# A change to a kernel

A Trainium2 kernel in raw Bass. Each change is traced through the code before it is run; then its result is given, and at the end why.

## The inputs

The reference program's inputs, by name, type and shape:

~~~text
x: float32 [32, 128, 128]
cond_1024: float32 [32, 128]
L0_cond_W_z: float32 [128, 128]
L0_cond_U_z: float32 [128, 128]
L0_cond_C_z: float32 [128, 128]
L0_cond_b_z: float32 [128]
L0_cond_W_r: float32 [128, 128]
L0_cond_U_r: float32 [128, 128]
L0_cond_C_r: float32 [128, 128]
L0_cond_b_r: float32 [128]
L0_cond_W: float32 [128, 128]
L0_cond_U: float32 [128, 128]
L0_cond_C: float32 [128, 128]
L0_cond_b: float32 [128]
L0_attn_W_in: float32 [128, 648]
L0_attn_conv_w: float32 [384, 16]
L0_attn_conv_b: float32 [384]
L0_attn_dt_bias: float32 [8]
L0_attn_A_log: float32 [8]
L0_attn_D: float32 [8]
L0_attn_init_states: float32 [8, 32, 64]
L0_attn_norm_w: float32 [256]
L0_attn_W_out: float32 [256, 128]
L0_attn_W_nl: float32 [128, 128]
L0_attn_b_nl: float32 [128]
L0_cond2_WQ_w: float32 [128, 1024]
L0_cond2_WQ_b: float32 [1024]
L0_cond2_WK_w: float32 [128, 1024]
L0_cond2_WK_b: float32 [1024]
L0_cond2_WV_w: float32 [128, 1024]
L0_cond2_WV_b: float32 [1024]
L0_cond2_WO_w: float32 [1024, 128]
L0_cond2_WO_b: float32 [128]
L0_ffn_router_kernel_DE: float32 [128, 8]
L0_ffn_kernel_gating_EDF: float32 [8, 128, 256]
L0_ffn_kernel_up_EDF: float32 [8, 128, 256]
L0_ffn_kernel_down_EFD: float32 [8, 256, 128]
L1_cond_Wx: float32 [128, 512]
L1_cond_Wh: float32 [128, 512]
L1_cond_b: float32 [512]
L1_attn_wq: float32 [128, 128]
L1_attn_bq: float32 [128]
L1_attn_wk: float32 [128, 128]
L1_attn_bk: float32 [128]
L1_attn_wv: float32 [128, 128]
L1_attn_bv: float32 [128]
L1_attn_wo: float32 [128, 128]
L1_attn_bo: float32 [128]
L1_attn_rel_bias: float32 [32, 16]
L1_cond2_Wx: float32 [128, 512]
L1_cond2_Wh: float32 [128, 512]
L1_cond2_b: float32 [512]
L1_ffn_sw1: float32 [128, 256]
L1_ffn_sw2: float32 [128, 256]
L1_ffn_sw3: float32 [256, 128]
L1_ffn_ew1: float32 [8, 128, 256]
L1_ffn_ew2: float32 [8, 128, 256]
L1_ffn_ew3: float32 [8, 256, 128]
L1_ffn_rw: float32 [128, 8]
L1_ffn_rb: float32 [8]
~~~

## The kernel

This version passes the check below. Parts that the changes do not touch are left out, as marked.

~~~python
import concourse.bass as bass
from concourse import mybir
from contextlib import ExitStack
from itertools import chain
import struct
F32 = mybir.dt.float32
F32R = mybir.dt.float32r
BF16 = mybir.dt.bfloat16
ALU = mybir.AluOpType
ACT = mybir.ActivationFunctionType
AX = mybir.AxisListType
NB, T, D = 32, 128, 128
# ... lines 13 to 21 left out
    def inc(self, name, *key, by=1):
        self.value[name] = self.value.get(name, 0) + by
        if self.counting:
            self.place[(name, *key)] = self.value[name]
        return self.sem(name), by
    def dma(self, name, *key):
        return self.inc(name, *key, by=16)
    def at(self, name, *key):
        if self.counting:
            return self.sem(name), 1
        return self.sem(name), self.place[(name, *key)]
# ... lines 33 to 55 left out
def mm(e, out, lhsT, rhs, start, stop):
    return e.matmul(out, lhsT, rhs, start=start, stop=stop, skip_group_check=True)
# ... lines 58 to 63 left out
        last = mm(e, out[j:j + 32, o:o + 32], w[:, j:j + 32], h, False, True)
    return last
def act(e, out, in_, func, bias=0.0, scale=1.0):
    return e.activation(out, in_, func, bias=bias, scale=scale)
def stt(e, out, a, s, b, op0, op1):
    return e.scalar_tensor_tensor(out=out, in0=a, scalar=s, in1=b, op0=op0, op1=op1)
# ... lines 70 to 73 left out
def red(e, out, a, op):
    return e.tensor_reduce(out, a, axis=AX.X, op=op)
def sel(e, out, in_, op, fill, base, pattern, cm):
    return e.affine_select(out=out, in_=in_, compare_op=op, fill=fill, base=base, pattern=pattern, channel_multiplier=cm)
def col(v):
    return v.rearrange("(p o) -> p o", o=1)
def flat(t, un):
    return t[:, un[0]:un[0] + len(un), :].rearrange("p b t -> p (b t)")
UNITS = [list(range(i, i + 4)) for i in range(0, NB, 4)]
# ... lines 83 to 98 left out
        for engine in (k.tensor, k.scalar, k.vector, k.gpsimd, k.sync):
# ... lines 100 to 107 left out
class Kernel:
    def __init__(self, nc, ctx, I, out):
        self.nc, self.ctx, self.I, self.out = nc, ctx, I, out
        self.sig = Signals(nc, ctx)
        self.at, self.inc, self.dma = self.sig.at, self.sig.inc, self.sig.dma
        sb = self.sb
# ... lines 114 to 119 stand in the diff
        with nc.sbuf_tensor("work", [128, 74 * 256], F32) as self.work:
            pass
        self.wres = sb("wres", [128, 14, 768], F32R)
        sb("worktail", [128, 74 * 256 - 14 * 768])
        self.catt = sb("catt", [128, 36 * 256])
# ... lines 125 to 131 left out
    def sb(self, name, shape, dt=F32):
        return self.ctx.enter_context(self.nc.sbuf_tensor(name, shape, dt))
    def area(self, base, shape, dt=F32):
# ... lines 135 to 138 left out
        t, at = base
        assert at + words <= t.shape[1], (at, words, t.shape)
        base[1] = at + words
# ... lines 142 to 146 left out
        elif len(shape) == 4:
            v = v.rearrange("p (a b c) -> p a b c", b=shape[2], c=shape[3])
        return v
    def then(self, e, instruction, name, *key):
        instruction.then_inc(*self.inc(name, *key))
        e.wait_ge(*self.at(name, *key))
# ... lines 153 to 192 left out
    def lay_constants(self):
        sb = self.sb
        self.ident = sb("ident", [128, 128])
        self.identb = sb("identb", [128, 128], BF16)
        self.tri = sb("tri", [128, 128])
        self.triq = sb("triq", [128, 128])
        self.low = sb("low", [128, 128])
        self.ones = sb("ones", [128, 128])
# ... lines 201 to 207 stand in the diff
        self.xt = self.area([self.work, 0], [128, NB, D])
    def constants_pool(self, e):
        at, inc, then = self.at, self.inc, self.then
        then(e, e.memset(self.ident[:], 0.0), "const", "zero")
        then(e, sel(e, self.ident[:], self.ident[:], ALU.not_equal, 1.0, 0, [[-1, 128]], 1), "const", "ident")
        e.tensor_copy(self.identb[:], self.ident[:]).then_inc(*inc("const", "identb"))
        then(e, e.memset(self.ones[:], 1.0), "const", "ones")
        sel(e, self.tri[:], self.ones[:], ALU.is_ge, 0.0, 0, [[1, 128]], -1).then_inc(*inc("const", "tri"))
        sel(e, self.low[:], self.ones[:], ALU.is_gt, 0.0, 0, [[-1, 128]], 1).then_inc(*inc("const", "low"))
        e.wait_ge(*at("const", "tri"))
# ... lines 218 to 225 stand in the diff
            yield
            then(e, sel(e, self.selc[:], self.selc[:], ALU.not_equal, 1.0, -16 * part, [[-1, 16], [0, 64]], 1),
                 "const", "selc", part)
        yield
        then(e, e.memset(self.h3[:], 0.5), "const", "h30")
        sel(e, self.h3[:], self.h3[:], ALU.not_equal, 1.0, -2, [[0, 1]], 1).then_inc(*inc("const", "h3"))
        for x in range(8):
            yield
            e.memset(self.rev[:, x:x + 1], float(8 - x)).then_inc(*inc("const", "rev"))
# ... lines 235 to 237 left out
        I, dma = self.I, self.dma
# ... lines 239 to 250 left out
    def load_pe(self, e):
        at, inc = self.at, self.inc
        e.wait_ge(*at("ld.cond"))
        e.wait_ge(*at("const", "ident"))
        e.transpose(self.bank[0][:, 0:32], self.cond[:], self.ident[0:32, 0:32]).then_inc(*inc("condt"))
        for u in range(8):
            B = self.bank[2 + u % 4]
# ... lines 258 to 261 left out
            for j in range(4):
                last = e.transpose(B[:, j * 128:(j + 1) * 128], self.xt[:, 4 * u + j, :], self.ident[:])
            last.then_inc(*inc("xt", u))
    def load_act(self, e):
        at, inc = self.at, self.inc
# ... lines 267 to 269 left out
        act(e, self.condT[:], self.bank[0][:, 0:32], ACT.Copy).then_inc(*inc("condT", 1))
        act(e, self.condT2[:], self.bank[0][:, 0:32], ACT.Copy, scale=2.0).then_inc(*inc("condT", 2))
        for u in range(0, 8, 2):
            e.wait_ge(*at("xt", u))
            act(e, flat(self.X, UNITS[u]), self.bank[2 + u % 4][:], ACT.Copy).then_inc(*inc("xin.act", u))
    def load_dve(self, e):
        at, inc = self.at, self.inc
        for u in range(1, 8, 2):
            e.wait_ge(*at("xt", u))
            e.tensor_copy(flat(self.X, UNITS[u]), self.bank[2 + u % 4][:]).then_inc(*inc("xin.dve", u))
    def lay_gru(self):
        sb = self.sb
# ... lines 282 to 297 left out
    def gru_condition_pe(self, e, g, odd):
        BR, BZ = self.gru_banks(8 * g + odd)
        mm(e, BR[:, 0:256].rearrange("p (g s b) -> p g s b", g=2, s=4), self.ident[:],
           bc(self.gV[:, 1:3, :], 2, 4), True, False)
        mm(e, self.gru_parts(g, odd)[2], self.ident[:], bc(self.gV[:, 0, :], 1, 4), True, False)
    def gru_inputs_pe(self, e, g, odd):
        at = self.at
        xq = self.X[:, :, 8 * g + odd:8 * g + 8:2]
# ... lines 306 to 313 left out
    def gru_pe(self, e):
        at, inc, gw = self.at, self.inc, self.gw
# ... lines 316 to 323 left out
        e.wait_ge(*at("const", "identb"))
        for _ in self.gru_inputs_pe(e, 0, 0):
            pass
        for t in range(T):
# ... lines 328 to 333 left out
            if t == 0:
                for _ in self.gru_inputs_pe(e, 0, 1):
                    pass
# ... lines 337 to 351 left out
    def gru_warm_pe(self, e, t, n):
        B = self.gru_banks(t // 8 * 8 + 9 - t % 8 // 4)[1]
        for _ in range(n):
            mm(e, B[:, 128:512].rearrange("p (a c) -> p a c", a=3), self.identb[:], bc(self.identb[:], 1, 3), t < 4, True)
    def gru_condition_act(self, e, g, odd, bank):
        BR, BZ = self.gru_banks(8 * g + odd)
        if bank == "R":
            act(e, BR[:, 0:256].rearrange("p (g s b) -> p g s b", g=2, s=4), bc(self.gV[:, 1:3, :], 2, 4), ACT.Copy).then_inc(
                *self.inc("gru.c", g, odd, bank))
        else:
            act(e, self.gru_parts(g, odd)[2], bc(self.gV[:, 0, :], 1, 4), ACT.Copy).then_inc(*self.inc("gru.c", g, odd, bank))
    def gru_act(self, e):
        at, inc, th = self.at, self.inc, self.gth
# ... lines 365 to 380 left out
    def gru_dve(self, e):
        at, inc, gw, gb, th = self.at, self.inc, self.gw, self.gb, self.gth
# ... lines 383 to 392 left out
        for t in range(T):
# ... lines 394 to 396 left out
            stt(e, self.grh[:], th[:, 1, :], 1.0, hp, ALU.add, ALU.mult).then_inc(*inc("gru.rh", t))
            e.wait_ge(*at("gru.tz", t))
            stt(e, self.gq[:], th[:, 0, :], -1.0, hp, ALU.add, ALU.mult).then_inc(*inc("gru.q", t))
            e.wait_ge(*at("gru.hh", t))
            stt(e, self.gzh[:], th[:, 0, :], 1.0, self.ghh[:], ALU.add, ALU.mult).then_inc(*inc("gru.k", t))
# ... lines 402 to 404 left out
            stt(e, hn, self.gq[:], -0.5, self.gzh[:], ALU.mult, ALU.add).then_inc(*inc("gru.h", t))
            yield
    def gru_pool(self, e):
        at, inc = self.at, self.inc
# ... lines 409 to 415 left out
    def lay_mamba(self):
        sb = self.sb
# ... lines 418 to 432 left out
        ar = lambda *s, dt=F32: self.area(w, list(s), dt)
# ... lines 434 to 440 left out
        for wk in range(2):
# ... lines 442 to 445 left out
            self.mw.append(m)
    def mprep_load(self, e):
        I = self.I
# ... lines 449 to 456 left out
        for c in range(2):
            pairs.append((self.nw[:, c:c + 1], col(I["L0_attn_norm_w"][c * 128:c * 128 + 128])))
            for j in range(4):
                pairs.append((self.dcol[32 * j:32 * j + 32, c:c + 1],
# ... lines 461 to 466 left out
        for _ in range(T - 6):
# ... lines 468 to 472 left out
    def mprep_act(self, e):
        for _ in range(14):
# ... lines 475 to 477 left out
        for _ in range(T - 20):
            yield
        e.wait_ge(*self.at("mprep.h0"))
        act(e, self.h0T[:], self.bank[1][0:64, 0:256], ACT.Copy, scale=0.5).then_inc(*self.inc("mprep.act", "h0"))
    def mprep_dve(self, e):
        at, inc = self.at, self.inc
        for _ in range(8):
# ... lines 485 to 490 left out
        e.wait_ge(*at("const", "ident"))
# ... lines 492 to 502 left out
    def mdt_pe(self, e):
        at, B = self.at, self.bank[0]
# ... lines 505 to 511 left out
        for _ in range(12):
            yield
        e.wait_ge(*at("mdt.dve", "a"))
        e.wait_ge(*at("const", "tri"))
# ... lines 516 to 518 left out
        at = self.at
        e.wait_ge(*at("mdt.dve", "e"))
        act(e, self.q1, self.q1, ACT.Exp).then_inc(*self.inc("mdt.act", "e"))
        for _ in range(12):
# ... lines 523 to 526 left out
    def mdt_dve(self, e):
        at, then = self.at, self.then
# ... lines 529 to 532 left out
        stt(e, ex, x, -1.0, x, ALU.mult, ALU.min).then_inc(*self.inc("mdt.dve", "e"))
# ... lines 534 to 552 left out
    def conv_pe(self, e):
        at, inc = self.at, self.inc
# ... lines 555 to 558 left out
        for u in range(8):
            for c in range(3):
                X = self.XP[n % 3]
# ... lines 562 to 578 left out
    def conv_act(self, e):
        at, inc = self.at, self.inc
# ... lines 581 to 594 left out
        for u in range(8):
            for c in range(3):
# ... lines 597 to 604 left out
                act(e, self.XP[n % 3][:, :, 16:144], BI[:].rearrange("p (b t) -> p b t", b=4), ACT.Copy).then_inc(
# ... lines 606 to 612 left out
        for _ in range(4):
            yield
        tanh(n - 1)
    def conv_dve(self, e):
        at, inc = self.at, self.inc
        def silu(n):
# ... lines 619 to 621 left out
            if c < 2:
                stt(e, cv[:, c, :], th, 1.0, cv[:, c, :], ALU.add, ALU.mult).then_inc(*inc("conv.silu", n))
            else:
                if u >= 3:
                    e.wait_ge(*at(f"mw{(u - 3) % 2}.pe", "y", (u - 3) // 2 * 4 + 3))
                stt(e, C0[0:64, :], th[64:128, :], 1.0, cv[64:128, c, :], ALU.add, ALU.mult).then_inc(*inc("conv.silu", "C"))
                stt(e, cv[0:64, c, :], th[0:64, :], 1.0, cv[0:64, c, :], ALU.add, ALU.mult).then_inc(*inc("conv.silu", n))
        for _ in range(4):
            yield
        n = 0
        for u in range(8):
            for c in range(3):
                X, acc = self.XP[n % 3], self.cvb[u % 4][:, c, :].rearrange("p (b t) -> p b t", b=4)
# ... lines 635 to 638 left out
                for k in range(NT, 16):
                    if k > NT:
                        e.wait_ge(*at("conv.acc", n, k - 1))
                    stt(e, acc, X[:, :, 1 + k:129 + k], self.cw[:, c, k:k + 1], acc, ALU.mult, ALU.add).then_inc(
# ... lines 643 to 656 left out
        for _ in range(MAMBA_UNIT_TURNS[wk][i]):
            yield
    def mamba_pe(self, e, wk):
        at, inc = self.at, self.inc
        m, pe, dve, a = self.mw[wk], f"mw{wk}.pe", f"mw{wk}.dve", f"mw{wk}.act"
        B0, B1, B2 = self.bank[3 * wk:3 * wk + 3]
        def sums(n):
# ... lines 664 to 667 left out
            if n > 4 and n % 4 == 1:
                e.wait_ge(*at(dve, "X", n // 4 - 1))
# ... lines 670 to 687 left out
        for _ in range(MAMBA_DT_TURNS):
            yield
        e.wait_ge(*at("const", "low"))
# ... lines 691 to 697 left out
        for i in range(4):
# ... lines 699 to 705 left out
            for j in range(4):
                n = 4 * i + j
                t_ = slice(j * 128, j * 128 + 128)
# ... lines 709 to 714 left out
                elif i:
# ... lines 716 to 733 left out
            for h in range(2):
# ... lines 735 to 737 left out
                elif n < 15:
# ... lines 739 to 741 left out
                for j in (2 * h, 2 * h + 1):
                    for c in range(2):
                        last = e.transpose(B2[:, j % 2 * 256 + c * 128:j % 2 * 256 + c * 128 + 128],
                                           m["y4"][:, j, c * 128:c * 128 + 128], self.ident[:])
# ... lines 746 to 759 left out
    def mamba_act(self, e, wk):
        at, inc = self.at, self.inc
        m, pe, dve, me = self.mw[wk], f"mw{wk}.pe", f"mw{wk}.dve", f"mw{wk}.act"
        B0, B1, B2 = self.bank[3 * wk:3 * wk + 3]
        def decay(n):
# ... lines 765 to 767 left out
            for h in range(8):
                last = act(e, m["E"][n % 2][:, h, :], self.tri[:], ACT.Copy, scale=self.adt[:, b, h:h + 1])
            last.then_inc(*inc(me, "E", n))
        def exps(n):
            ef = m["E"][n % 2].rearrange("p h t -> p (h t)")
            for i, B in enumerate((B1, B2)):
                e.wait_ge(*at(pe, "lo", n, i))
                act(e, ef[:, 512 * i:512 * i + 512], B[:], ACT.Exp).then_inc(*inc(me, "ex", n, i))
# ... lines 776 to 788 left out
        for _ in range(MAMBA_DT_TURNS):
            yield
        e.wait_ge(*at("mdt.dve", "a"))
        e.wait_ge(*at("const", "tri"))
# ... lines 793 to 800 left out
        for i in range(4):
# ... lines 802 to 823 left out
            for h in range(2):
# ... lines 825 to 827 left out
                act(e, m["yT"][:, :, h * 256:h * 256 + 256].rearrange("p c (j t) -> p j c t", j=2),
                    B2[:].rearrange("p (j c t) -> p j c t", j=2, c=2), ACT.Copy).then_inc(*inc(me, "yT", i, h))
# ... lines 830 to 840 left out
    def mamba_dve(self, e, wk):
        at, inc, then = self.at, self.inc, self.then
        m, pe, me, a = self.mw[wk], f"mw{wk}.pe", f"mw{wk}.dve", f"mw{wk}.act"
        B0, B1, B2 = self.bank[3 * wk:3 * wk + 3]
        def gate(n):
            z = m["z"][n % 2]
            e.wait_ge(*at(a, "z", n))
            stt(e, z, z, 1.0, B1[:, 0:256], ALU.add, ALU.mult).then_inc(*inc(me, "zz", n))
        for _ in range(MAMBA_DT_TURNS + 4):
# ... lines 850 to 852 left out
        e.wait_ge(*at("const", "triq"))
        for i in range(4):
# ... lines 855 to 859 left out
            for j in range(4):
# ... lines 861 to 884 left out
                then(e, e.tensor_tensor(y, y, B0[:, 0:256], ALU.add), me, "y", n)
# ... lines 886 to 890 left out
            then(e, ts(e, m["ss"][:], m["ss"][:], 1 / 256, ALU.mult, 4e-5, ALU.add), me, "sm", i)
# ... lines 892 to 900 left out
            then(e, ts(e, m["tm"][:], m["tm"][:], 1.0, ALU.add), me, "t1", i)
# ... lines 902 to 908 left out
            stt(e, flat(self.X, ub), B1[:], self.bnl[:], flat(self.X, ub), ALU.add, ALU.add).then_inc(*inc(me, "X", i))
            yield
    def mamba_pool(self, e, wk):
        for i in range(4):
            ub = UNITS[wk + 2 * i]
            e.wait_ge(*self.at(f"mw{wk}.dve", "X", i))
            e.tensor_tensor(flat(self.X, ub), flat(self.X, ub), flat(self.G, ub), ALU.add).then_inc(
                *self.inc(f"mw{wk}.pool", "X", i))
# ... lines 917 to 919 left out
    def lay_cond2(self):
        sb = self.sb
        self.ckc = sb("ckc", [128, 2, 8])
# ... lines 923 to 925 left out
        ar = lambda *s, dt=F32: self.area(ca, list(s), dt)
        self.WQ, self.WK, self.WO = ar(128, 8, 128), ar(128, 8, 128), ar(128, 8, 128)
        self.Gak = ar(128, NB, 16)
        self.cak = ar(128, NB, 16)
# ... lines 930 to 936 left out
        self.bqb = self.area(w, [128, 8, 128])
        self.avt = self.area(w, [64, 8, 128])
        self.wqk = [[self.hr[2 * i + h] for h in range(2)] for i in range(2)]
        w = [self.work, 0]
# ... lines 941 to 947 stand in the diff
    def cond2_biases_load(self, e):
        I = self.I
        e.dma_start(self.bo[:], col(I["L0_cond2_WO_b"])).then_inc(*self.dma("ld.cb"))
        for c in range(8):
            for d, n in ((self.ckc[:, 0, :], "L0_cond2_WQ_b"), (self.ckc[:, 1, :], "L0_cond2_WK_b"),
                         (self.bv, "L0_cond2_WV_b")):
                e.dma_start(d[:, c:c + 1], col(I[n][c * 128:c * 128 + 128])).then_inc(*self.dma("ld.cb"))
    def mamba_end(self, e):
        for wk in range(2):
            e.wait_ge(*self.at(f"mw{wk}.pool", "X", 3))
    def mamba_first_end(self, e):
        e.wait_ge(*self.at("mw0.pool", "X", 3))
# ... lines 960 to 970 left out
    def cprep_sp(self, e):
        self.cprep_load(e, "sync")
        e.wait_ge(*self.at("cprep.act", "av", 1))
# ... lines 974 to 982 left out
    def cprep_pe(self, e):
        at, inc, bank = self.at, self.inc, self.bank
# ... lines 985 to 993 left out
        for g in range(2):
            for i in range(4):
                last = e.transpose(bank[6 + g][:, i * 128:i * 128 + 128], self.WQ[:, 4 * g + i, :], self.ident[:])
# ... lines 997 to 1001 left out
        for g in range(2):
# ... lines 1003 to 1006 left out
            last.then_inc(*inc("cprep.pe", "av", g))
# ... lines 1008 to 1013 left out
        last.then_inc(*inc("cprep.pe", "Gak"))
        e.wait_ge(*at("cprep.dve", "bqb"))
        e.wait_ge(*at("cprep.act", "av", 0))
# ... lines 1017 to 1019 left out
        last.then_inc(*inc("cprep.pe", "cak"))
        yield
    def cprep_act(self, e):
        at, inc = self.at, self.inc
# ... lines 1024 to 1026 left out
        for g in range(2):
            e.wait_ge(*at("cprep.pe", "wq", g))
            act(e, self.wqT[:, 4 * g:4 * g + 4, :].rearrange("p c m -> p (c m)"), self.bank[6 + g][:], ACT.Copy).then_inc(
                *inc("cprep.act", "wq", g))
        yield
        def split(i):
            for h in range(2):
                act(e, self.wqk[i][h][0][:], (self.WQ, self.WK)[i][:, 4 * h:4 * h + 4, :].rearrange("p c m -> p (c m)"),
                    ACT.Copy).then_inc(*inc("cprep.act", "w", i, h))
        split(0)
        yield
        for g in range(2):
            e.wait_ge(*at("cprep.pe", "av", g))
            act(e, self.avt[:, 4 * g:4 * g + 4, :].rearrange("p c m -> p (c m)"), self.bank[1 + g][0:64, :],
                ACT.Copy).then_inc(*inc("cprep.act", "av", g))
# ... lines 1042 to 1044 left out
    def cprep_end_act(self, e):
        self.mamba_end(e)
        for B, x, name in ((self.bank[0], self.Gak, "Gak"), (self.bank[1], self.cak, "cak")):
            e.wait_ge(*self.at("cprep.pe", name))
            act(e, x.rearrange("p b (c i) -> p c i b", c=8), B[:].rearrange("p (c i b) -> p c i b", c=8, i=2),
                ACT.Copy).then_inc(*self.inc("cprep.act", name))
    def cprep_dve(self, e):
        at, inc = self.at, self.inc
# ... lines 1053 to 1057 left out
        for i in range(2):
            r = slice(64 * i, 64 * i + 64)
            for d, o, b in ((self.akb, 0, self.ckc[:, 1, :]), (self.avb, 256, self.bv[:])):
                last = e.tensor_tensor(d[r, :, i, :], self.bank[0][r, o:o + 256].rearrange("p (c b) -> p c b", c=8),
                                       bc(b[r], 2, 32), ALU.add)
        last.then_inc(*inc("cprep.dve", "akv"))
        e.tensor_copy(self.bqb, bc(self.ckc[:, 0, :], 2, 128)).then_inc(*inc("cprep.dve", "bqb"))
# ... lines 1065 to 1076 left out
    def cond2_ring_free(self, e, wk, i, r):
# ... lines 1078 to 1082 left out
        if p < 16:
            name = ("cd%d.dve" % wk, "p", i, p // 2, 2) if p % 2 else ("cd%d.act" % wk, "k", i, p // 2)
        elif p < 19:
            name = ("cd%d.act" % wk, "AT", i, p - 16)
        else:
            name = ("cd%d.dve" % wk, "v", i, (p - 19) // 3, (p - 19) % 3)
        e.wait_ge(*self.at(*name))
    def cond2_att(self, wk, i, c):
        return self.at(f"cd{wk}.dve" if c in (3, 7) else f"cd{wk}.pool", "att", i, c)
    def cond2_pe(self, e, wk):
# ... lines 1093 to 1120 stand in the diff
                wq, wk_ = ([x[:, c % 4 * 128:c % 4 * 128 + 128] for x in w_[c // 4]] for w_ in self.wqk)
                self.cond2_ring_free(e, wk, i, 2 * c)
                mm3(e, Bk[:], wk_, [x[:] for x in xr], True, True).then_inc(*inc(pe, "k", i, c))
                self.cond2_ring_free(e, wk, i, 2 * c + 1)
                mm3(e, Bq[:], wq, [x[:] for x in xr], True, True).then_inc(*inc(pe, "q", i, c))
                yield
                yield
                if c:
# ... lines 1129 to 1141 stand in the diff
                self.cond2_ring_free(e, wk, i, 16 + j)
                Bt = self.cond2_ring(wk, 43 * i + 16 + j)[:].bitcast(BF16)
                for k in range(4):
                    last = e.transpose(Bt[0:48, k * 128:k * 128 + 128], Av[:, k, j, :, :].rearrange("p q h -> p (q h)"),
                                       self.identb[:])
# ... lines 1147 to 1151 left out
            for k, b in enumerate(un):
                last = mm(e, Bs[:, k * 128:k * 128 + 128], self.avo[:, b, :], self.a0[wk][:, k * 128:k * 128 + 128],
# ... lines 1154 to 1161 left out
            def wo(c):
                e.wait_ge(*self.cond2_att(wk, i, c))
                mm(e, Bs[:], self.WO[:, c, :], m["att"][c % 2], False, c == 7).then_inc(*inc(pe, "o", i, c))
# ... lines 1165 to 1172 left out
            for c in (6, 7):
                wo(c)
                yield
            yield
    def cond2_act(self, e, wk):
# ... lines 1178 to 1184 stand in the diff
        def split(i):
            if i:
                e.wait_ge(*at(pe, "q", i - 1, 7))
            act(e, self.gr[wk][0][:], flat(self.X, UNITS[wk + 2 * i]), ACT.Copy).then_inc(*inc(a, "x", i))
        split(0)
        for i in range(4):
            un = UNITS[wk + 2 * i]
            for c in range(8):
                Bk = self.cond2_ring(wk, 43 * i + 2 * c)
                e.wait_ge(*at(pe, "k", i, c))
                if i:
                    e.wait_ge(*at(dve, "v", i - 1, c, 2))
                act(e, m["KP"][:, c, :, 1:129], Bk[:].rearrange("p (b t) -> p b t", b=4), ACT.Identity,
                    bias=self.ckc[:, 1, c:c + 1]).then_inc(*inc(a, "k", i, c))
                yield
# ... lines 1200 to 1209 stand in the diff
            yield
            yield
            e.wait_ge(*at(pe, "a0", i))
            act(e, self.a0[wk], Bs[0:16, :], ACT.Copy).then_inc(*inc(a, "a0", i))
            for j in range(3):
# ... lines 1215 to 1218 left out
                if i == 0:
                    e.wait_ge(*at(f"cd{wk}.pool", "zero"))
                act(e, m["AT"][0:48, j, :], Bt[0:48, 0:512], ACT.Copy).then_inc(*inc(a, "AT", i, j))
# ... lines 1222 to 1227 left out
            act(e, flat(self.G, un), Bs[:], ACT.Identity, bias=self.bo[:]).then_inc(*inc(a, "G", i))
            yield
    def cond2_dve(self, e, wk):
        at, inc, then = self.at, self.inc, self.then
        m, pe, dve, a = self.cd[wk], f"cd{wk}.pe", f"cd{wk}.dve", f"cd{wk}.act"
        KP, pr, sc, R = m["KP"], m["pr"], m["sc"], m["R"]
        four = lambda x: x.rearrange("p (b t) -> p b t", b=4)
# ... lines 1235 to 1241 stand in the diff
            e.wait_ge(*at(a, "x", i))
            e.tensor_tensor(self.gr[wk][1][:], flat(self.X, UNITS[wk + 2 * i]), self.gr[wk][0][:].bitcast(F32),
                            ALU.subtract).then_inc(*inc(dve, "x", i))
        split(0)
        for i in range(4):
            un = UNITS[wk + 2 * i]
            def product(c, j):
                Bq, n = self.cond2_ring(wk, 43 * i + 2 * c + 1), 3 * c + j
# ... lines 1250 to 1260 stand in the diff
                    product(c - 1, 2)
                yield
                product(c, 0)
                yield
                product(c, 1)
                yield
# ... lines 1267 to 1275 stand in the diff
            e.wait_ge(*at(a, "e", i))
            then(e, red(e, m["sm"], sc, ALU.add), dve, "sum", i)
            then(e, e.reciprocal(m["sm"], m["sm"]), dve, "r", i)
            then(e, e.tensor_tensor(sc, sc, bc(m["sm"], 2, 4), ALU.mult), dve, "w", i)
            if i:
                e.wait_ge(*at(pe, "At", i - 1, 2))
            then(e, e.tensor_copy(Av[:, :, :, 0, :], S3), dve, "A0", i)
            then(e, e.tensor_tensor(R3, S3, Av[:, :, :, 0, :], ALU.subtract), dve, "R0", i)
            then(e, e.tensor_copy(Av[:, :, :, 1, :], R3), dve, "A1", i)
            then(e, e.tensor_tensor(R3, R3, Av[:, :, :, 1, :], ALU.subtract), dve, "R1", i)
            e.tensor_copy(Av[:, :, :, 2, :], R3).then_inc(*inc(dve, "A", i))
            yield
            yield
            for c in range(8):
                if c == 4 and i < 3:
                    split(i + 1)
                for j in range(3):
# ... lines 1293 to 1305 stand in the diff
                if c in (3, 7):
# ... lines 1307 to 1313 stand in the diff
            yield
    def cond2_pool(self, e, wk):
        at, inc = self.at, self.inc
        m, pe, dve = self.cd[wk], f"cd{wk}.pe", f"cd{wk}.dve"
        KP, pr = m["KP"], m["pr"]
        self.mamba_end(e)
        if wk:
            e.wait_ge(*at("cprep.act", "cak"))
            e.wait_ge(*at("cprep.avo"))
        e.memset(KP[:, :, :, 0:1], 0.0)
        e.memset(KP[:, :, :, 129:130], 0.0).then_inc(*inc(f"cd{wk}.pool"))
        e.memset(m["AT"], 0.0).then_inc(*inc(f"cd{wk}.pool", "zero"))
# ... lines 1326 to 1338 stand in the diff
                elif i:
                    e.wait_ge(*at(pe, "o", i - 1, c + 6))
                elif c == 0:
                    e.wait_ge(*at("cprep.avo"))
                e.tensor_tensor(av, u0, u1, ALU.add).then_inc(*inc(f"cd{wk}.pool", i, c))
                if c not in (3, 7):
                    e.wait_ge(*at(f"cd{wk}.pool", i, c))
                    e.wait_ge(*at(dve, "v", i, c, 2))
                    e.tensor_tensor(av, av, u2, ALU.add).then_inc(*inc(f"cd{wk}.pool", "att", i, c))
# ... lines 1348 to 1351 left out
    def lay_moe(self):
        sb = self.sb
# ... lines 1354 to 1356 left out
        ar = lambda *s, dt=F32: self.area(w, list(s), dt)
# ... lines 1358 to 1367 left out
        ar = lambda *s, dt=F32: self.area(c, list(s), dt)
        R = self.rt = {"pr": ar(128, 28, 8)}
# ... lines 1370 to 1377 left out
        sb = self.sb
# ... lines 1379 to 1387 left out
    def lind_pool(self, e):
        then = self.then
        e.memset(self.b3[:], 0.0).then_inc(*self.inc("const", "b3"))
        then(e, e.memset(self.lind[:], 0.0), "const", "lind0")
        for base in (0, 32, 64):
            yield
            then(e, sel(e, self.lind[:], self.lind[:], ALU.not_equal, 1.0, -base, [[0, 4], [-1, 4], [0, 32]], 1),
                 "const", "lind", base)
# ... lines 1396 to 1407 left out
    def route_parts(self, li, u):
        o = 0 if li or u < 1 else 4 * (u - 1)
        return slice(o, o + 4)
# ... lines 1411 to 1416 left out
    def cond2_end(self, e):
        for wk in range(2):
            e.wait_ge(*self.at(f"cd{wk}.act", "G", 3))
    def weight_load(self, e, li, x):
        I = self.I
# ... lines 1422 to 1428 left out
    def lstm_load(self, e, li):
        I, n = self.I, ("L1_cond", "L1_cond2")[li]
        wx, wh = (I[n + x].rearrange("k (g e) -> k g e", g=4) for x in ("_Wx", "_Wh"))
        b = I[n + "_b"].rearrange("(g e) -> g e", g=4)
        for to, of in ((slice(0, 2), slice(0, 2)), (slice(2, 3), slice(3, 4)), (slice(3, 4), slice(2, 3))):
# ... lines 1434 to 1437 left out
        I = self.I
# ... lines 1439 to 1444 left out
        at, dma, E = self.at, self.dma, 8 + li
# ... lines 1446 to 1483 left out
        inc, lw = self.inc, self.lw
# ... lines 1485 to 1491 left out
    def lstm_prep_dve(self, e, li):
        at, inc, then = self.at, self.inc, self.then
        b3, b4, r4, q4 = self.b3, self.b4, self.r4, self.q4
        e.wait_ge(*at("ld.lstm", li))
        e.wait_ge(*at("const", "h3"))
        e.wait_ge(*at("const", "b3"))
# ... lines 1498 to 1506 left out
    def lstm_inputs_pe(self, e, li, q):
        B, BO = self.lstm_banks(q)
        B3, B1 = (x.rearrange("p (s g b) -> p s g b", s=4, b=32) for x in (B[:, 0:384], BO[:, 0:128]))
        xq = self.X[:, :, 4 * q:4 * q + 4]
# ... lines 1511 to 1520 left out
    def lstm_step_pe(self, e, li, t):
        at, inc = self.at, self.inc
        if t == 0:
# ... lines 1524 to 1529 left out
            for _ in self.lstm_inputs_pe(e, li, 0):
                pass
# ... lines 1532 to 1535 left out
        B, BO = self.lstm_banks(t // 4)
        for g in range(4):
            D, o = (BO, t % 4 * 32) if g == 3 else (B, t % 4 * 96 + 32 * g)
# ... lines 1539 to 1544 left out
    def lstm_warm_pe(self, e, t):
        B = self.lstm_banks(t // 4 + 1)[1]
        for _ in range(2):
            mm(e, B[:, 128:512].rearrange("p (a c) -> p a c", a=3), self.identb[:], bc(self.identb[:], 1, 3), False, True)
    def lstm_gates_act(self, e, li, t):
        B, BO = self.lstm_banks(t // 4)
        e.wait_ge(*self.at("l.pe", "z", li, t))
        act(e, self.lth[:, 0:96], B[:, t % 4 * 96:t % 4 * 96 + 96], ACT.Tanh).then_inc(*self.inc("l.act", "a", li, t))
# ... lines 1553 to 1557 left out
    def lstm_step_dve(self, e, li, t):
        at, inc, th, pq = self.at, self.inc, self.lth, self.lpq
# ... lines 1560 to 1562 left out
        self.then(e, stt(e, pq[:], th[:, 0:64], 1.0, th[:, 64:128], ALU.add, ALU.mult), "l.dve", "pq", li, t)
        stt(e, th[:, 96:128], pq[:, 32:64], 0.5, pq[:, 0:32], ALU.mult, ALU.add).then_inc(*inc("l.dve", "D", li, t))
# ... lines 1565 to 1567 left out
        stt(e, self.lh[:, t % 4, :], th[:, 128:160], 1.0, self.ltc[:], ALU.add, ALU.mult).then_inc(*inc("l.dve", "h", li, t))
# ... lines 1569 to 1574 left out
    def route_logits_pe(self, e, li, u):
# ... lines 1576 to 1579 left out
        B = self.route_bank(li, u)
# ... lines 1581 to 1596 left out
    def route_exp_act(self, e, li, u):
        pr, = self.route_tiles(li, u, "pr")
        e.wait_ge(*self.at("m.dve", "sub", li, u))
        act(e, pr, pr, ACT.Exp).then_inc(*self.inc("m.act", "ex", li, u))
# ... lines 1601 to 1604 left out
    def route_turn_act(self, e, li, u):
# ... lines 1606 to 1608 left out
        act(e, self.WT[u % 2], self.bank[7][0:8, :], ACT.Copy).then_inc(*self.inc("m.act", "WT", li, u))
    def route_max_dve(self, e, li, u):
        at, inc, then = self.at, self.inc, self.then
        n = "m.dve"
        pr, m1 = self.route_tiles(li, u, "pr", "m1")
# ... lines 1614 to 1619 left out
        else:
            then(e, e.tensor_copy(pr, P), n, "pr", li, u)
            then(e, red(e, m1, pr, ALU.max), n, "max", li, u)
            e.tensor_tensor(pr, pr, bc(m1, 2, 8), ALU.subtract).then_inc(*inc(n, "sub", li, u))
    def route_top_dve(self, e, li, u):
        at, inc, then = self.at, self.inc, self.then
        n = "m.dve"
        pr, f1, f2, mk, m1, m2, q1 = self.route_tiles(li, u, "pr", "f1", "f2", "mk", "m1", "m2", "q1")
# ... lines 1628 to 1636 left out
        e.wait_ge(*at("const", "rev"))
# ... lines 1638 to 1655 left out
    def route_weight_dve(self, e, li, u):
        at, inc, then = self.at, self.inc, self.then
# ... lines 1658 to 1666 left out
        e.tensor_tensor(f1, f1, f2, ALU.add).then_inc(*inc(n, "W", li, u))
        yield
    def unit_split_act(self, e, li, u):
# ... lines 1670 to 1673 left out
        act(e, self.tokens(self.gr[u % 2][0][:]), self.chunk(self.G, u), ACT.Copy).then_inc(*self.inc("m.act", "gr", li, u))
# ... lines 1675 to 1688 left out
        last = [n for n in range(max(k - 3, 0), k) if other(n) == other(k)]
        return (self.bank[0], self.bank[4]) if other(k) else (self.bank[2], self.bank[3]), last[-1] if last else None
    def mix_pe(self, e, li):
        at, inc, E = self.at, self.inc, 8 + li
        BO = self.bank[6]
# ... lines 1694 to 1701 left out
        for beat, k, t in self.beats(li):
# ... lines 1703 to 1730 left out
            if 0 <= d < 16 * E:
# ... lines 1732 to 1734 left out
                elif d == 0 and li == 0:
                    e.wait_ge(*at("m.dve", "pr", 0, 1))
# ... lines 1737 to 1748 left out
        for _ in prep:
            pass
    def silu_act(self, e, li, k):
        at = self.at
# ... lines 1753 to 1757 left out
    def mix_act(self, e, li):
        at, inc, E = self.at, self.inc, 8 + li
# ... lines 1760 to 1769 left out
        for beat, k, t in self.beats(li):
# ... lines 1771 to 1778 left out
            if li and 2 <= beat < 20:
                x, h = (beat - 2) // 2, beat % 2
                self.weight_hi_act(e, 1, x, slice(384 * h, 384 * h + 384)).then_inc(*inc("m.act", "w", 1, x, h))
# ... lines 1782 to 1784 left out
            if 0 <= j < 16 * E:
# ... lines 1786 to 1788 left out
                act(e, self.hr[j % 4][0][:], self.hh[j % 4], ACT.Copy).then_inc(*inc("m.act", "h", li, j))
# ... lines 1790 to 1802 left out
            if li and d % (2 * E) == 2 * E - 1 and 0 <= u < 8:
# ... lines 1804 to 1806 left out
                act(e, self.og, self.bank[7][:], ACT.Copy).then_inc(*inc("m.act", "og", u))
            if beat >= APREP_BEAT:
                next(prep, None)
        for _ in prep:
# ... lines 1811 to 1818 left out
    def mix_dve(self, e, li):
        at, inc, E = self.at, self.inc, 8 + li
        BO = self.bank[6]
# ... lines 1822 to 1834 left out
        for beat, k, t in self.beats(li):
            if t is not None:
                self.lstm_step_dve(e, li, t)
            if li and 2 <= beat < 20:
                x, h = (beat - 2) // 2, beat % 2
                e.wait_ge(*at("m.act", "w", 1, x, h))
                self.weight_lo(e, x, slice(384 * h, 384 * h + 384)).then_inc(*inc("m.dve", "w", 1, x, h))
# ... lines 1842 to 1866 left out
            if d % (2 * E) == 2 * E - 1 and 0 <= u < 8:
# ... lines 1868 to 1871 left out
                e.tensor_tensor(self.tokens(self.ot) if li else Xu, Xu, O, ALU.add).then_inc(*inc("m.dve", "x", li, u))
# ... lines 1873 to 1889 left out
        for _ in prep:
            pass
    def mix_pool(self, e, li):
        at, inc = self.at, self.inc
# ... lines 1894 to 1903 left out
        for _ in fill:
# ... lines 1905 to 1907 left out
        ar = lambda *s, dt=F32: self.area(ca, list(s), dt)
# ... lines 1909 to 1925 left out
        ar = lambda *s, dt=F32: self.area(w, list(s), dt)
# ... lines 1927 to 1939 left out
        I = self.I
# ... lines 1941 to 1946 left out
    def aprep_pe(self, e):
        at, inc, B = self.at, self.inc, self.bank[7]
# ... lines 1949 to 1955 left out
        mm(e, B[:, 0:1], self.awT[3], self.abv, True, True).then_inc(*inc("aprep.pe", "bv"))
# ... lines 1957 to 1967 left out
    def aprep_act(self, e):
        at, inc, B = self.at, self.inc, self.bank[7]
# ... lines 1970 to 1975 left out
        for g in range(8):
# ... lines 1977 to 1979 left out
            act(e, d, B[:].rearrange("p (q h) -> p h q", h=16), ACT.Copy).then_inc(*inc("aprep.act", "b", g))
            yield
    def aprep_dve(self, e):
        at, inc, then, rel, relb = self.at, self.inc, self.then, self.rel, self.relb
# ... lines 1984 to 1996 left out
        e.tensor_tensor(self.ab[:, 3:4], self.ab[:, 3:4], self.bank[7][:, 0:1], ALU.add).then_inc(*inc("aprep.dve", "bo"))
# ... lines 1998 to 2006 left out
    def attn_pe(self, e):
        at, inc, bank = self.at, self.inc, self.bank
        B1, B2, BV, M0, M1 = bank[0:2], bank[2:4], bank[4:6], bank[6], bank[7]
        Mb = M1[:].bitcast(BF16)
        for s, n2, n1, pair in self.attn_slots():
# ... lines 2012 to 2031 left out
            if n1 is not None:
# ... lines 2033 to 2037 left out
                B = B1[n1 % 2]
# ... lines 2039 to 2059 left out
            if 0 <= n < 128:
                u, x = n // 8, n % 8
                i, g = x // 4, x % 4
                B = BV[u % 2]
# ... lines 2064 to 2079 left out
    def attn_act(self, e):
        at, inc = self.at, self.inc
        B2, M0, M1 = self.bank[2:4], self.bank[6], self.bank[7]
        for s, n2, n1, pair in self.attn_slots():
# ... lines 2084 to 2112 left out
            if u is not None:
# ... lines 2114 to 2116 left out
                act(e, self.anT, self.bank[7][:].bitcast(BF16)[0:48, 512:768], ACT.Copy).then_inc(*inc("at.act", "nT", u))
# ... lines 2118 to 2121 left out
    def attn_dve(self, e):
        at, inc, then = self.at, self.inc, self.then
        B1, B2, BV, nm = self.bank[0:2], self.bank[2:4], self.bank[4:6], self.anm
        self.attn_begin(e)
        for s, n2, n1, pair in self.attn_slots():
            if n2 is not None:
# ... lines 2128 to 2131 left out
                e.tensor_tensor(self.aP[n2 % 4].rearrange("p h q -> p (h q)"), B2[n2 % 2][:],
                                self.bT[:, 4 * g:4 * g + 4, :].rearrange("p h q -> p (h q)"), ALU.add).then_inc(
# ... lines 2134 to 2144 left out
            if u is not None:
                B = BV[u % 2]
# ... lines 2147 to 2150 left out
                e.tensor_tensor(self.aO, B[:, 0:256], self.arc, ALU.mult).then_inc(*inc("at.dve", "o", u))
            u = pair(-A_OUT - 1)
            if u is not None:
                Xu = flat(self.X, PAIRS[u])
                e.wait_ge(*at("at.pe", "wo", u))
                stt(e, Xu, BV[u % 2][:, 0:256], self.ab[:, 3:4], Xu, ALU.add, ALU.add).then_inc(*inc("at.dve", "x", u))
    def afill_pool(self, e):
        inc, then = self.inc, self.then
# ... lines 2159 to 2175 left out
        at, inc, then = self.at, self.inc, self.then
# ... lines 2177 to 2200 left out
    def attn_sp(self, e):
        at, dma = self.at, self.dma
        for u in range(16):
# ... lines 2204 to 2207 left out
            Q, K, sc, y = self.aQ[u % 4], self.aK[u % 4], self.ascr[u % 2], u % 2
            if u >= 2:
                e.wait_ge(*at(f"at.qk{y}", u - 2))
            for i in range(2):
                e.wait_ge(*at("at.act", "qk"[i], u))
                for row in range((1, 3)[i]):
                    e.dma_start(sc[i][row].rearrange("d h t -> h d t"), self.aq[i][:, 0, :]).then_inc(*dma("at.scr", u))
            for i in range(2):
                e.wait_ge(*at("at.pool", "qk", u, i))
                for row, q in ((3, 1), (4, 1), (5, 2)) if i else ((1, 1), (2, 2)):
                    e.dma_start(sc[i][row].rearrange("d h t -> h d t"), self.aq[i][:, q, :]).then_inc(*dma("at.scr", u))
# ... lines 2219 to 2257 left out
    data = {name: inputs[name] for name in _INS}
# ... lines 2259 to 2267 left out
~~~

## The check

Each version is built for the chip and then run in the instruction-level simulator with its race detector on. The run must end, and the outputs must be finite and agree with the reference within bounds. A version can fail by a data race, a semaphore race, a deadlock, NaN or inf, wrong values, a read of memory that it has not written, or a refusal by the build. The simulator fills memory that was never written with NaN and refuses most reads of bytes that still belong to an earlier tile.

## Change 1, to the kernel above

~~~diff
--- before.py
+++ after.py
@@ -114,6 +114,8 @@
         self.X = sb("X", [128, NB, T])
         self.G = sb("G", [128, NB, T])
         self.bank = [ctx.enter_context(nc.psum_tensor(f"B{i}", [128, 512], F32)) for i in range(8)]
+        with nc.sbuf_tensor("spare", [128, 3072], F32) as self.spare:
+            pass
         self.wr = [[sb(f"wr{i}{j}", [128, 768], F32R) for j in range(2)] for i in range(2)]
         self.gr = [[sb(f"gr{i}{j}", [128, 512], F32R) for j in range(2)] for i in range(2)]
         self.hr = [[sb(f"hr{i}{j}", [128, 512], F32R) for j in range(2)] for i in range(4)]
@@ -201,7 +203,7 @@
         self.cond = sb("condt", [32, 128])
         self.condT = sb("condT", [128, 32])
         self.condT2 = sb("condT2", [128, 32])
-        self.blk = sb("blk", [128, 2])
+        self.selh = sb("selh", [128, 8, 32])
         self.selc = sb("selc", [128, 16, 64], BF16)
         self.rev = sb("rev", [128, 8])
         self.h3 = sb("h3", [4, 1])
@@ -218,8 +220,11 @@
         ts(e, self.triq[:], self.tri[:], 0.25, ALU.mult).then_inc(*inc("const", "triq"))
     def late_constants_pool(self, e):
         inc, then = self.inc, self.then
-        then(e, sel(e, self.blk[:], self.ones[:, 0:2], ALU.is_ge, 0.0, 0, [[-64, 2]], 1), "const", "blk0")
-        sel(e, self.blk[:], self.blk[:], ALU.is_ge, 0.0, 63, [[64, 2]], -1).then_inc(*inc("const", "blk"))
+        then(e, e.memset(self.selh[:], 0.0), "const", "selh0")
+        for half in range(2):
+            r = slice(64 * half, 64 * half + 64)
+            sel(e, self.selh[r], self.selh[r], ALU.not_equal, 1.0, -half, [[-2, 8], [1, 32]], 0).then_inc(
+                *inc("const", "selh", half))
         yield
         then(e, e.memset(self.selc[:], 0.0), "const", "selc0")
         for part in range(3):
@@ -941,7 +946,7 @@
         ar = lambda *s, dt=F32: self.area(w, list(s), dt)
         self.cd = []
         for wk in range(2):
-            self.cd.append({"KP": ar(128, 8, 4, 130), "pr": [ar(128, 512) for _ in range(5)], "sc": ar(128, 64, 4),
+            self.cd.append({"KP": ar(128, 8, 4, 130), "pr": [ar(128, 512) for _ in range(5)] + [self.spare[:, 512 * wk:512 * wk + 512]], "sc": ar(128, 64, 4),
                             "m": ar(128, 64), "sm": ar(128, 64), "R": ar(128, 64, 4),
                             "A": ar(128, 4 * 3, 48, dt=BF16), "AT": ar(128, 3, 512, dt=BF16),
                             "att": [ar(128, 512) for _ in range(2)]})
@@ -1093,28 +1098,24 @@
         at, inc = self.at, self.inc
         m, pe, dve, a = self.cd[wk], f"cd{wk}.pe", f"cd{wk}.dve", f"cd{wk}.act"
         Bs = self.bank[3 * wk + 2]
-        S3 = Bs[:, 0:256].rearrange("p (b h j) -> p b h j", b=4, h=16)
+        sT = m["pr"][0]
         for _ in range(COND2_LAG * wk):
             yield
         xr = self.gr[wk]
         e.wait_ge(*at("cprep.act", "cak"))
         e.wait_ge(*at("cprep.dve", "w", 1, 1))
-        e.wait_ge(*at("const", "blk"))
+        e.wait_ge(*at("const", "selh", 1))
         for i in range(4):
             un = UNITS[wk + 2 * i]
             def scores(c):
+                e.wait_ge(*at(dve, "p", i, c, 2))
                 for j in range(3):
-                    e.wait_ge(*at(dve, "p", i, c, j))
-                    for k in range(4):
-                        for r in range(0, 128, 32):
-                            last = mm(e, S3[r:r + 32, k, 2 * c:2 * c + 2, j + 1],
-                                      m["pr"][(3 * c + j) % 5][:, k * 128 + r:k * 128 + r + 32], self.blk[:], False, False)
-                    last.then_inc(*inc(pe, "s", i, c, j))
+                    last = mm(e, Bs[32 * j:32 * j + 32, :], self.selh[:, c, :], m["pr"][(3 * c + j) % 6], c == 0, c == 7)
+                last.then_inc(*inc(pe, "s", i, c))
             if i:
                 e.wait_ge(*at(a, "G", i - 1))
             for k, b in enumerate(un):
-                for r in range(0, 128, 32):
-                    mm(e, S3[r:r + 32, k, :, 0], self.X[:, b, r:r + 32], self.Gak[:, b, :], k == 0, False)
+                mm(e, Bs[96:112, k * 128:k * 128 + 128], self.Gak[:, b, :], self.X[:, b, :], k == 0, True)
             e.wait_ge(*at(dve, "x", i))
             for c in range(8):
                 Bk, Bq = self.cond2_ring(wk, 43 * i + 2 * c), self.cond2_ring(wk, 43 * i + 2 * c + 1)
@@ -1129,13 +1130,19 @@
                     scores(c - 1)
                 yield
             scores(7)
-            for _ in range(4):
+            yield
+            yield
+            e.wait_ge(*at(a, "sT", i))
+            for k in range(4):
+                last = e.transpose(Bs[:, k * 128:k * 128 + 112], sT[0:112, k * 128:k * 128 + 128], self.ident[0:112, 0:112])
+            last.then_inc(*inc(pe, "st", i))
+            for _ in range(3):
                 yield
             e.wait_ge(*at(dve, "w", i))
             Sv = m["sc"].rearrange("p (b h) j -> p b j h", b=4)
             Av = m["A"].rearrange("p (b j) (q h) -> p b j q h", b=4, q=3)
             for k in range(4):
-                last = e.transpose(Bs[0:16, k * 128:k * 128 + 128], Sv[:, k, 0, :], self.ident[:])
+                last = e.transpose(Bs[0:16, k * 128:k * 128 + 128], Sv[:, k, 3, :], self.ident[:])
             last.then_inc(*inc(pe, "a0", i))
             e.wait_ge(*at(dve, "A", i))
             for j in range(3):
@@ -1178,7 +1185,7 @@
         at, inc = self.at, self.inc
         m, pe, dve, a = self.cd[wk], f"cd{wk}.pe", f"cd{wk}.dve", f"cd{wk}.act"
         Bs = self.bank[3 * wk + 2]
-        S3 = Bs[:, 0:256].rearrange("p (b h j) -> p b h j", b=4, h=16)
+        S4 = Bs[:].rearrange("p (b j x) -> p b j x", b=4, j=4)[:, :, :, 0:16]
         for _ in range(COND2_LAG * wk):
             yield
         e.wait_ge(*at(f"cd{wk}.pool"))
@@ -1200,10 +1207,13 @@
                 yield
                 yield
             yield
-            e.wait_ge(*at(pe, "s", i, 7, 2))
+            e.wait_ge(*at(pe, "s", i, 7))
+            act(e, m["pr"][0][0:112], Bs[0:112, :], ACT.Copy).then_inc(*inc(a, "sT", i))
+            yield
+            e.wait_ge(*at(pe, "st", i))
             if i:
                 e.wait_ge(*at(pe, "At", i - 1, 2))
-            act(e, m["sc"], S3.rearrange("p b h j -> p (b h) j"), ACT.Copy).then_inc(*inc(a, "s", i))
+            act(e, m["sc"].rearrange("p (b h) j -> p b j h", b=4), S4, ACT.Copy).then_inc(*inc(a, "s", i))
             yield
             e.wait_ge(*at(dve, "sm", i))
             act(e, m["sc"], m["sc"], ACT.Exp, scale=0.125).then_inc(*inc(a, "e", i))
@@ -1235,7 +1245,7 @@
         Av = m["A"].rearrange("p (b j) (q h) -> p b j q h", b=4, q=3)
         Sv = sc.rearrange("p (b h) j -> p b j h", b=4)
         Rv = R.rearrange("p x y -> p (x y)").rearrange("p (b j h) -> p b j h", b=4, j=4)
-        S3, R3 = Sv[:, :, 1:4, :], Rv[:, :, 1:4, :]
+        S3, R3 = Sv[:, :, 0:3, :], Rv[:, :, 0:3, :]
         for _ in range(COND2_LAG * wk):
             yield
         def split(i):
@@ -1250,11 +1260,11 @@
                 if j == 0:
                     e.wait_ge(*at(pe, "q", i, c))
                     e.wait_ge(*at(a, "k", i, c))
-                if n >= 5:
-                    e.wait_ge(*at(pe, "s", i, (n - 5) // 3, (n - 5) % 3))
+                if n >= 6:
+                    e.wait_ge(*at(pe, "s", i, (n - 6) // 3))
                 elif i and n == 0:
                     e.wait_ge(*self.cond2_att(wk, i - 1, 7))
-                stt(e, four(pr[n % 5]), four(Bq[:]), self.ckc[:, 0, c:c + 1], KP[:, c, :, j:j + 128], ALU.add,
+                stt(e, four(pr[n % 6]), four(Bq[:]), self.ckc[:, 0, c:c + 1], KP[:, c, :, j:j + 128], ALU.add,
                     ALU.mult).then_inc(*inc(dve, "p", i, c, j))
             for c in range(8):
                 if c:
@@ -1267,9 +1277,10 @@
             product(7, 2)
             yield
             yield
+            yield
             S4 = sc.rearrange("p (b h) j -> p b h j", b=4)
             e.wait_ge(*at(a, "s", i))
-            then(e, e.tensor_tensor(S4[:, :, :, 0], S4[:, :, :, 0], self.cak[:, un[0]:un[0] + 4, :], ALU.add), dve, "s0", i)
+            then(e, e.tensor_tensor(S4[:, :, :, 3], S4[:, :, :, 3], self.cak[:, un[0]:un[0] + 4, :], ALU.add), dve, "s0", i)
             then(e, red(e, m["m"], sc, ALU.max), dve, "m", i)
             e.tensor_tensor(sc, sc, bc(m["m"], 2, 4), ALU.subtract).then_inc(*inc(dve, "sm", i))
             yield
@@ -1293,13 +1304,13 @@
                     n = 24 + 3 * c + j
                     B = self.cond2_ring(wk, 43 * i + 19 + 3 * c + j)
                     e.wait_ge(*at(pe, "b", i, c, j))
-                    if n < 29:
-                        e.wait_ge(*at(pe, "s", i, (n - 5) // 3, (n - 5) % 3))
-                    elif (n - 29) % 3 < 2:
-                        e.wait_ge(*at(f"cd{wk}.pool", i, (n - 29) // 3))
+                    if n < 30:
+                        e.wait_ge(*at(pe, "s", i, (n - 6) // 3))
+                    elif n % 3 < 2:
+                        e.wait_ge(*at(f"cd{wk}.pool", i, (n - 30) // 3))
                     else:
-                        e.wait_ge(*self.cond2_att(wk, i, (n - 29) // 3))
-                    e.tensor_tensor(four(pr[n % 5]), four(B[:]), KP[:, c, :, j:j + 128], ALU.mult).then_inc(
+                        e.wait_ge(*self.cond2_att(wk, i, (n - 30) // 3))
+                    e.tensor_tensor(four(pr[n % 6]), four(B[:]), KP[:, c, :, j:j + 128], ALU.mult).then_inc(
                         *inc(dve, "v", i, c, j))
                     if j < 2:
                         yield
@@ -1307,7 +1318,7 @@
                     e.wait_ge(*at(f"cd{wk}.pool", i, c))
                     e.wait_ge(*at(dve, "v", i, c, 2))
                     av = m["att"][c % 2]
-                    e.tensor_tensor(av, av, pr[(24 + 3 * c + 2) % 5], ALU.add).then_inc(*inc(dve, "att", i, c))
+                    e.tensor_tensor(av, av, pr[(3 * c + 2) % 6], ALU.add).then_inc(*inc(dve, "att", i, c))
                 yield
             yield
             yield
@@ -1326,13 +1337,13 @@
         for _ in range(COND2_LAG * wk):
             yield
         for i in range(4):
-            for _ in range(29):
+            for _ in range(30):
                 yield
             for c in range(8):
                 yield
                 yield
                 av = m["att"][c % 2]
-                u0, u1, u2 = (pr[(24 + 3 * c + j) % 5] for j in range(3))
+                u0, u1, u2 = (pr[(3 * c + j) % 6] for j in range(3))
                 e.wait_ge(*at(dve, "v", i, c, 1))
                 if c >= 2:
                     e.wait_ge(*at(pe, "o", i, c - 2))
~~~

### Trace

1. The hunks, in order.
- New F32 tensor `spare` [128, 3072], opened and closed by `with ...: pass`, just before `wr`, `gr`, `hr`.
- `blk` becomes `selh` [128, 8, 32].
- `late_constants_pool`: memset of `selh`, two selects on partition halves, keys ("selh", 0/1) on `const`.
- `pr` gains slot 5, `spare[:, 512*wk:512*wk+512]`.
- `cond2_pe`: scores go to `Bs[32j:32j+32]`, the Gak matmul to `Bs[96:112]`; key "s" loses j; wait on ("selh", 1).
- `cond2_pe`: four transposes of `sT = pr[0]` into `Bs`, keys "sT", "st"; the a0 transpose takes slot 3.
- `cond2_act`: view `S4`; copy `Bs[0:112]` to `pr[0]`; copy `S4` to `sc`.
- `cond2_dve`: slices 0:3, `cak` added at slot 3, ring 5 to 6 with new waits, one more yield.
- `cond2_pool`: ring of 6, 30 yields.

2. Where `spare` lies. The printed idiom `with nc.sbuf_tensor("work", [128, 74 * 256], F32) as self.work: pass` is followed by `wres` (14*768 words) and `sb("worktail", [128, 74 * 256 - 14 * 768])`. The tail pads to exactly the size of `work`, so later tensors are laid over a closed one. For `spare`: `wr` is 4 tensors of 768 words, 3072 words in all, exactly its size. So slot 5 of wk 0 is words 0:512 of `wr00`; for wk 1 it is words 512:768 of `wr00` and 0:256 of `wr01`. SBUF grows only by `selh`, about 1,000 bytes a partition.

3. Does cond2 use `wr`? The printed cond2 code uses `self.gr[wk]`, `self.wqk` (built from `hr`) and `work` areas; none of these is in the 3072 words. The users of `wr` are in left-out lines. Under the name `spare`, DVE `product(1, 2)` (n = 5) writes all 512 columns and increments ("p", i, 1, 2); `scores(1)` waits on ("p", i, 1, 2) before it reads `pr[5]`. Write precedes read. The operand is F32 like slots 0 to 4, so no dtype differs.

4. `selh` values. With `ident`, `not_equal` and fill 1.0 puts 1 where the expression is zero. Here the expression is `-half - 2c + x` with channel multiplier 0, so the 1 is at x = 2c + half, at most 15. Columns 16 to 31 stay 0. `selh[:, c, :]` thus sums partitions 0:64 into row 2c and 64:128 into row 2c+1, as `blk` did per column. Both selects follow the waited memset and touch disjoint partitions, starting at 0 and 64.

5. Does `at("const", "selh", 1)` cover half 0? The two selects have no wait between them. The Trainium skill, GPSIMD Engine Reference, says a core starts the next instruction once its own share is done, and that an instruction completes only when all eight cores report done. Each core takes the first select before the second, so the count for half 1 needs both increments. The code then waits on ("const", "selc0"), a higher count of the same semaphore, on the issuing engine itself.

6. Accumulation in `Bs`. The Trainium skill, PSUM — Partial Sum Buffer, says a first matmul clears bits over the bank on only the quadrants it writes, and groups in different quadrants are independent. Gak: k = 0 starts in quadrant 3 and writes columns 0:128; k = 1..3 find clear bits in their own columns and overwrite. Scores: c = 0 starts quadrants 0, 1, 2 in turn, 512 columns each, one bank; c = 1..7 add, with zeros outside rows 2c, 2c+1. Rows 0:112 are all written, rows 16:32 of each quadrant as zeros. Output starts 0, 32, 64, 96 match the printed `out[j:j + 32, ...]` form and the old `r` loop.

7. The `sT` copy. ACT waits ("s", i, 7), the last score matmul. The Trainium skill, TensorE: Matmul & The Clock Gate, states that matmuls complete in program order, so Gak and all scores have landed, and the last reader of `pr[0]` (n = 18, `scores(6)`) is done. Its writer, product n = 18, is behind ("p", i, 7, 2). PE waits "sT" before the transposes overwrite `Bs`, so bank access is exclusive.

8. Transposes. Input [112, 128], identity [112, 112], output [128, 112] at columns k*128. `S4` reads, per b, columns j*32 + 0:16; for j = 3 that is 96:112, written. Columns 112:128 are not read. `sc` viewed as [b, j, h] has shape 4, 4, 16, equal to `S4`. Slots 0..2 are taps, slot 3 is Gak; `S3`, `R3`, the `cak` add and `Sv[:, k, 3, :]` all agree. The a0 transpose into `Bs` waits (dve, "w", i), which follows (a, "s", i).

9. Product ring. n = 6 (c = 2, j = 0) writes slot 0 and waits ("s", i, 0); n = 11 writes slot 5, waits ("s", i, 1); n = 23 waits ("s", i, 5). Each is the reader of n − 6. `scores(c)` needs only ("p", i, c, 2), issued as `product(c - 1, 2)` at the head of the next turn, whose waits point to older scores; no cycle forms. For i > 0, n = 0 waits `cond2_att(wk, i - 1, 7)`, a DVE add after the pool's c = 7 add; pool c = 6 (slots 0..2) is earlier on the same counter. Slots 3..5 were last read by those c = 7 adds.

10. Second use of the ring: does n = 24 overwrite `pr[0]` while the transposes read `sT`? Its printed ring wait is only ("s", i, 6). But DVE has passed `at(a, "s", i)`, and ACT waited ("st", i) before that copy; ("b", i, 0, 0) is also later on PE. The read is finished. n = 29 waits ("s", i, 7). n = 30 writes slot 0, read by pool as u0 of c = 0, and waits (pool, i, 0). n = 32 writes slot 2, u2 of c = 0, waits `cond2_att(.., 0)`. n = 47 writes slot 5, u2 of c = 5, waits att 5: (47 − 30)//3 = 5. Since 24 % 6 = 0, `(3c + j) % 6` on pool and in the DVE add names the slots written.

11. Removed waits: the per-j "p" waits are covered by the j = 2 count, and ("const", "blk") has no printed user left. `cond2_ring_free` uses ("p", i, p//2, 2), unchanged. Yields: PE goes 4 to 5, ACT, DVE and pool gain one each, so the interleaving stays aligned.

12. Weighing. No fault follows from the printed lines. The riskiest new access is slot 5 over the bytes of `wr00`/`wr01`: `scores(1)` reads it only after ("p", i, 1, 2), and `cond2_end` exists to gate later phases, but the uses of `wr` are left out. A race with, or clobber of, an early load into `wr` ranks first among possible faults, then a build refusal. The forecast is a pass.

Verdict before the run: it passes the check (chance of passing: 62 in 100).

### Result

The version failed with a data race.

~~~text
RaceCondition: Serialization hazard (Pool instruction with Q7 core 0 reading SBUF partitions 64-79 then Pool instruction with Q7 core 4 reading SBUF partitions 64-79): the earlier instruction is Pool instruction #21 and engine Pool is only synchronized with Pool instructions through #19 when the current instruction issues; two Q7 cores both reading, or both writing, the same 16 SBUF partitions at the same time can corrupt data and hang the Pool engine (seen on trn2 hardware). Make the Pool engine wait for the earlier instruction's completion before it issues the current one.
Earlier instruction:
I-34072 :  PL TensorScalarAffineSelect out=[dt.float32@selh_set+16384:[[256, 64], [1, 256]]] in=[R[Pool_val_1065353216_34073], dt.float32@selh_set+16384:[[256, 64], [1, 256]]] base=-1 pattern=[[-2, 8], [1, 32]] channel_multiplier=0 compare_op=AluOpType.not_equal fill_value=nan  update:S[s_const]++1
Current instruction:
I-34076 :  PL TensorScalarPtr wait:S[s_gru.h]>=8 out=[dt.float32@G_set+6:[[4096, 128], [128, 32]]] in=[dt.float32@gh0_set:[[32, 128], [1, 32]], 0.5] op0=AluOpType.mult reverse0=False op1=AluOpType.bypass reverse1=False apply_transpose=False is_tensor_scalar_addr=False is_scalar_tensor_tensor=False is_tensor_tensor_scan=False negate_second_output=False  update:S[s_gru.g]++1
~~~

## Trying a fix

The message names Pool instruction #21, the second select on `selh`: offset 16384 is 64 rows of 256 elements, and `base=-1` is `half` = 1. Q7 cores are counted from the operand's start partition, so core 0 serves partitions 64-79 there. The later Pool instruction, from `gh0` into `G`, starts at partition 0, so core 4 serves them. The memset's `then` synchronizes only through #19, and the two selects merely increment `const`. After `yield` the instruction on `G` can issue while core 0 still reads. The new slice `r` with `then_inc` set this off. Step 5 relied on the later selc0 wait, which comes after that instruction. Pool must await the select before yielding; waiting inside the loop also protects every later Pool instruction. No other printed Pool operand starts above partition 0.

~~~diff
--- before.py
+++ after.py
@@ -224,6 +224,6 @@
         for half in range(2):
             r = slice(64 * half, 64 * half + 64)
-            sel(e, self.selh[r], self.selh[r], ALU.not_equal, 1.0, -half, [[-2, 8], [1, 32]], 0).then_inc(
-                *inc("const", "selh", half))
+            then(e, sel(e, self.selh[r], self.selh[r], ALU.not_equal, 1.0, -half, [[-2, 8], [1, 32]], 0),
+                 "const", "selh", half)
         yield
         then(e, e.memset(self.selc[:], 0.0), "const", "selc0")
~~~

`then` keeps each increment and key and adds a wait on the same engine, so both selects finish before Pool issues anything else. Counts on `const` do not change, and each wait needs only increments already issued, so no deadlock arises. The risk left is a second fault that this early stop hid: `spare` lies over `wr`, whose uses are left out, and the new score ring has not yet run. A pass is more likely than not. Chance of passing: 68 in 100.

The patched version passed the check.

The run confirms that a Pool wait behind the half-1 select removes the reported hazard and that no second fault was hidden in the simulator; the patched version was not run on a chip. The patch cures the fault. Its wait behind half 0 is more than needed: the two selects have disjoint partitions, and Pool issues nothing else between them. No run tested one wait alone.

## Why change 1 failed

The rule is that two Q7 cores must not both read, or both write, the same 16 partitions at once, whatever tensors they touch. It comes from the message. Issue order does not keep it, as step 5 had noted: a core starts the next instruction once its own share is done. The second of the old `blk` selects also had no wait, but it spanned all 128 partitions from 0, which kept each core on its own.

The trace in hindsight. Steps 4 and 5 reached the selects and checked the wrong neighbours. Step 4 closed with "touch disjoint partitions, starting at 0 and 64", which is true, but it did not ask which Q7 core serves each half.

Step 5 answered when the count of `const` is complete, not what Pool may issue before that. The printed `yield` hands the turn to another stream of the same engine, and no step asked what that stream issues. The printed code showed a new partition-offset Pool operand, no wait behind it, and `then` on the neighbouring `selc` selects.

Step 12 ranked the overlap of `spare` with `wr` first. The patched version keeps it, and the simulator finds no fault there. Its sentence "No fault follows from the printed lines" is false, and so is its forecast of a pass: even without another stream, the next printed Pool instruction, the `selc` memset, writes partitions 64 to 79 through core 4 with no wait behind the half-1 select, which writes them through core 0. The wait on ("const", "selc0") that step 5 named stands behind that memset, not before it.

To carry over. When a change adds a GpSimd instruction whose operand starts at a partition other than 0, check each Pool instruction, before it or after it, that through another core reads partitions it reads or writes partitions it writes. A wait by Pool for the completion of the earlier of the two, or an explicit drain of Pool, must stand between them, also where another stream issues the later one after a `yield`. Disjoint tensors do not close this.
